# Rotary causal attention with LayerNorm and low-rank expert feed-forward layer

A Trainium2 kernel in raw Bass, and a series of changes to it. Each change is traced through the code, then its result is given.

The kernel runs three blocks: `project_block` makes rotated q and k, split into three bf16 parts, and v; `attention_block` computes causal softmax attention; `ffn_block` applies the output projection, normalisation and the feed-forward part. In attention, 16 groups of four heads go through `body(g, r, k, on)`, each with the twelve entries of `STEPS`. While group g is scored, the row maxima of groups g + 1 and g + 2 are computed in the order of `MSTEPS`, combined, transposed, negated, split by the Pool engine into `m_parts` and loaded as three extra rows of `q_sb`. Most attention buffers are rings of three or four slots. Every engine has its own instruction stream, and counting semaphores such as `st_done`, `exp_done`, `max_done`, `pv_done` and `evac_done` order the streams.

## The inputs

The reference program's inputs, by name, type and shape:

~~~text
L0_attn_hidden_states: float32 [2, 1024, 512]
L0_attn_qkv_w: float32 [512, 1536]
L0_attn_qkv_b: float32 [1536]
L0_attn_out_w: float32 [512, 512]
L0_attn_out_b: float32 [512]
L0_ffn_W: float32 [512, 512]
L0_ffn_b: float32 [512]
L0_ffn_A: float32 [512, 32]
L0_ffn_Bmat: float32 [32, 512]
L0_ffn_LiMEs: float32 [8, 32]
~~~

## The kernel

This version passes the check below. Parts that the changes do not touch are left out, as marked.

~~~python
import concourse.bass as bass
from concourse import mybir
from contextlib import ExitStack
F32, F32R, BF16 = mybir.dt.float32, mybir.dt.float32r, mybir.dt.bfloat16
ALU, ACT, AX = mybir.AluOpType, mybir.ActivationFunctionType, mybir.AxisListType
RMAX = bass.bass_isa.ReduceOp.max
P = 128
BATCH, SEQ, EMB, HEADS = 2, 1024, 512, 32
TOKENS = BATCH * SEQ
DIM = EMB // HEADS
HALF = DIM // 2
KT = EMB // P
HG = 4
GROUPS = BATCH * HEADS // HG
CHUNK = 512
PARTS = 3
ROWS = 6 * DIM
MASK = -66504.0
SCALE = DIM ** -0.5
LN_EPS = 1e-5
TILES = SEQ // P
RING = 3
EXPERTS, RANK = 8, 32
SCALING = 16.0 / RANK
FFN = EMB + RANK
FH = FFN // 2
RC = 2 * P
RCHUNKS = TOKENS // RC
STEPS = [(j, h) for j in range(TILES) for h in range(2) if 512 * (h + 1) > P * j]
NS = len(STEPS)
MSTEPS = [(7, 0), (7, 1), (6, 1), (6, 0), (5, 1), (5, 0), (4, 1), (4, 0), (3, 0), (2, 0), (1, 0), (0, 0)]
LEAD = 7
LAG = 2
PRING = 4
M_STEP = NS - LEAD + 1
LAST_0 = max(s for s, (j, h) in enumerate(STEPS) if h == 0)
DIAG = [s for s, (j, h) in enumerate(STEPS) if P * j >= 512 * h]
Q_PARTS = [0, 0, 0, 1, 1, 2]
K_PARTS = [0, 1, 2, 0, 1, 0]
def q_range(s):
    j, h = STEPS[s]
    return max(P * j, 512 * h), 512 * (h + 1)
def project_block(nc, t, qk_scratch, v_all):
    xT, wqkv, bqk, bv, cos, sin2 = t["xT"], t["wqkv"], t["bqk"], t["bv"], t["cos"], t["sin2"]
    with ExitStack() as ctx:
        sb = lambda n, s, d=F32: ctx.enter_context(nc.sbuf_tensor(n, s, d))
        sem = lambda n: ctx.enter_context(nc.semaphore(n))
# ... lines 48 to 63 left out
        pair_ps = [ctx.enter_context(nc.psum_tensor(f"pair_ps{i}", [P, 2, 512], F32)) for i in range(2)]
        v_ps = [ctx.enter_context(nc.psum_tensor(f"v_ps{i}", [P, 512], F32)) for i in range(2)]
        w_loaded = [sem(f"w_loaded{i}") for i in range(3)]
        x_loaded, tables_loaded = sem("x_loaded"), sem("tables_loaded")
        w_hi_done, w_lo_done = sem("w_hi_done"), sem("w_lo_done")
        x_hi_done, x_lo_done = sem("x_hi_done"), sem("x_lo_done")
        pair_done, v_done = sem("pair_done"), sem("v_done")
        pair_free, v_free = sem("pair_free"), sem("v_free")
        ab_ready, cos_done, sin_done = sem("ab_ready"), sem("cos_done"), sem("sin_done")
        rot_done, hi_done, rest_done = sem("rot_done"), sem("hi_done"), sem("rest_done")
        mid_done, lo_done = sem("mid_done"), sem("lo_done")
        ab_free = sem("ab_free")
        stored = [sem(f"stored{i}") for i in range(2)]
        sp_gate = sem("sp_gate")
        block = ctx.enter_context(nc.Block())
        STORES = 2 * PARTS * 16
        @block.sync
        def _(sp):
            sp.dma_start(w_raw[0][:, :, :], wqkv[:, :, 0:512]).then_inc(w_loaded[0], 16)
            sp.dma_start(x_raw[:, :, :], xT[:, :, 0:CHUNK]).then_inc(x_loaded, 16)
            sp.dma_start(qk_bias[:, :], bqk).then_inc(tables_loaded, 16)
            sp.dma_start(cos_t[:, :], cos).then_inc(tables_loaded, 16)
            sp.dma_start(sin_t[:, :, :], sin2).then_inc(tables_loaded, 16)
            sp.dma_start(w_raw[1][:, :, :], wqkv[:, :, 512:1024]).then_inc(w_loaded[1], 16)
            sp.dma_start(v_bias[:, :], bv.partition_broadcast(P)).then_inc(tables_loaded, 16)
            sp.wait_ge(w_lo_done, 1)
            sp.dma_start(w_raw[0][:, :, :], wqkv[:, :, 1024:1536]).then_inc(w_loaded[2], 16)
            with sp.Fori(0, BATCH) as b:
                for c in range(2):
                    n = 2 * b + c
                    sp.wait_ge(x_hi_done, n + 1)
                    sp.wait_ge(x_lo_done, n + 1)
                    sp.sem_inc(sp_gate, 1)
                    nxt = (2 * b + 1) * CHUNK if c == 0 else (2 - 2 * b) * CHUNK
                    sp.dma_start(x_raw[:, :, :], xT[:, :, bass.ds(nxt, CHUNK)]).then_inc(x_loaded, 16)
                    for p in range(4):
                        m = 8 * b + 4 * c + p
                        sp.wait_ge(lo_done, m + 1)
                        for part in range(PARTS):
                            for half in range(2):
                                dst = qk_scratch[p // 2][bass.ds(8 * b + 4 * (p % 2), 4), part,
                                                         32 * half:32 * half + 32, c * CHUNK:(c + 1) * CHUNK]
                                src = parts[p % 2][:, part, half, :]
                                sp.dma_start(dst, src).then_inc(stored[p % 2], 16)
            for i in range(2):
                sp.wait_ge(stored[i], STORES * 4 * BATCH + 1)
            sp.wait_ge(x_loaded, 16 * 5)
        @block.scalar
        def _(act):
            for i in range(2):
                act.sem_inc(stored[i], 1)
            act.sem_inc(pair_free, 2)
            def split_w(i):
                act.wait_ge(w_loaded[i], 16)
                act.activation(w_hi[:, :, 512 * i:512 * i + 512], w_raw[i % 2][:, :, :], ACT.Copy).then_inc(w_hi_done, 1)
            split_w(0)
            act.wait_ge(x_loaded, 16)
            act.activation(x_hi[0][:, :, :], x_raw[:, :, :], ACT.Copy).then_inc(x_hi_done, 1)
            split_w(1)
            split_w(2)
            act.wait_ge(tables_loaded, 64)
            with act.Fori(0, BATCH) as b:
                for c in range(2):
                    for p in range(5):
                        m = 8 * b + 4 * c + p
                        if p < 4:
                            act.wait_ge(pair_done, m + 1)
                            act.wait_ge(ab_free, 2 * m + 2)
                            for half in range(2):
                                act.activation(ab[p % 2][:, half, :], pair_ps[p % 2][:, half, :], ACT.Identity,
                                               bias=qk_bias[:, 2 * p + half:2 * p + half + 1]).then_inc(ab_ready, 1)
                            act.wait_ge(ab_ready, 2 * m + 2)
                            act.sem_inc(pair_free, 1)
                        if p > 0:
                            act.wait_ge(rest_done, m)
                            act.activation(parts[(p - 1) % 2][:, 1], rest[:, :, :], ACT.Copy).then_inc(mid_done, 1)
                        if p < 4:
                            act.wait_ge(rot_done, m + 1)
                            act.wait_ge(stored[p % 2], STORES * (4 * b + 2 * c + p // 2) + 1)
                            act.activation(parts[p % 2][:, 0], rotated[p % 2][:, :, :], ACT.Copy).then_inc(hi_done, 1)
                    act.wait_ge(x_loaded, 16 * (2 * b + c) + 32)
                    act.activation(x_hi[1 - c][:, :, :], x_raw[:, :, :], ACT.Copy).then_inc(x_hi_done, 1)
        @block.vector
        def _(dve):
# ... lines 148 to 194 left out
        def _(pool):
            pool.wait_ge(tables_loaded, 64)
            with pool.Fori(0, BATCH) as b:
                for c in range(2):
                    for p in range(4):
                        m = 8 * b + 4 * c + p
                        pool.wait_ge(ab_ready, 2 * m + 2)
                        pool.wait_ge(cos_done, m + 1)
                        for half in range(2):
                            pool.tensor_tensor(with_sin[p % 2][:, half, :], ab[p % 2][:, 1 - half, :],
                                               sin_t[:, half, c * CHUNK:(c + 1) * CHUNK], ALU.mult).then_inc(sin_done, 1)
                        pool.wait_ge(sin_done, 2 * m + 2)
                        pool.sem_inc(ab_free, 1)
        @block.tensor
        def _(pe):
            with pe.Fori(0, BATCH) as b:
                for c in range(2):
                    pe.wait_ge(x_lo_done, 2 * b + c + 1)
                    terms = ((x_hi[c], w_hi), (x_lo[c], w_hi), (x_hi[c], w_lo))
                    for p in range(4):
                        m = 8 * b + 4 * c + p
                        pe.wait_ge(w_lo_done, p // 2 + 1)
                        pe.wait_ge(pair_free, m + 1)
                        for half in range(2):
                            w0 = P * (2 * p + half)
                            for i, (xs, ws) in enumerate(terms):
                                for k in range(KT):
                                    last = pe.matmul(pair_ps[p % 2][:, half, :], ws[:, k, w0:w0 + P], xs[:, k, :],
                                                     start=(i + k == 0), stop=(i == 2 and k == KT - 1))
                        last.then_inc(pair_done, 1)
                    pe.wait_ge(w_lo_done, 3)
                    for v in range(4):
                        pe.wait_ge(v_free, 8 * b + 4 * c + v + 1)
                        for i, (xs, ws) in enumerate(terms):
                            for k in range(KT):
                                last = pe.matmul(v_ps[v % 2][:, :], xs[:, k, P * v:P * v + P], ws[:, k, 2 * EMB:3 * EMB],
                                                 start=(i + k == 0), stop=(i == 2 and k == KT - 1))
                        last.then_inc(v_done, 1)
def attention_block(nc, t, qk_scratch, v_all, ctx_scratch, sum_scratch, ident, wts):
    with ExitStack() as ctx:
        sb = lambda n, s, d=F32: ctx.enter_context(nc.sbuf_tensor(n, s, d))
        sem = lambda n: ctx.enter_context(nc.semaphore(n))
        NR = ROWS + PARTS
        q_sb = [sb(f"q_sb{i}", [P, HG, SEQ], BF16) for i in range(RING)]
        k_sb = [sb(f"k_sb{i}", [P, HG, SEQ], BF16) for i in range(RING)]
        v_sb = [sb(f"v_sb{i}", [P, TILES, HG, 32]) for i in range(RING)]
        probs = [sb(f"probs{i}", [P, HG, 512]) for i in range(PRING)]
        ctx_sb = [sb(f"ctx_sb{i}", [P, SEQ]) for i in range(RING)]
        mask = sb("mask", [P, 512])
        scratch = [sb(f"scratch{i}", [P, 512], BF16) for i in range(3)]
        mx_a = [sb(f"mx_a{i}", [P, HG, TILES]) for i in range(RING)]
        mx_b = sb("mx_b", [P, HG, TILES // 2])
        neg = sb("neg", [32, P])
        neg_rest = sb("neg_rest", [32, P])
        m_parts = [sb(f"m_parts{i}", [32, PARTS, P], BF16) for i in range(RING)]
        w_raw = [sb("o_raw", [P, KT, EMB]), sb("f_raw", [P, KT, FFN])]
        st_ps = [ctx.enter_context(nc.psum_tensor(f"st_ps{i}", [P, 512], F32)) for i in range(3)]
        mx_ps = [ctx.enter_context(nc.psum_tensor(f"mx_ps{i}", [P, 512], F32)) for i in range(3)]
        o_ps = ctx.enter_context(nc.psum_tensor("o_ps", [P, 2, 512], F32))
        loaded = [sem(f"loaded{i}") for i in range(RING)]
        m_row = [sem(f"m_row{i}") for i in range(RING)]
        ctx_stored = [sem(f"ctx_stored{i}") for i in range(RING)]
        st_done, exp_done, mask_done, pv_done = sem("st_done"), sem("exp_done"), sem("mask_done"), sem("pv_done")
        mx_done, max_done, comb_done = sem("mx_done"), sem("max_done"), sem("comb_done")
        m_split, m_rest = sem("m_split"), sem("m_rest")
        v_staged, evac_done, const_done, mask_set = sem("v_staged"), sem("evac_done"), sem("const_done"), sem("mask_set")
        dve_gate, pool_gate = sem("dve_gate"), sem("pool_gate")
        fw_loaded, fw_hi, fw_lo = sem("fw_loaded"), sem("fw_hi"), sem("fw_lo")
        block = ctx.enter_context(nc.Block())
        LOADS = 9 * 16
        STORES = 5 * 16
        G0, G1 = 1, 13
        def turns(eng, body, first, last):
# ... lines 268 to 272 left out
            for g in range(G1, last):
                body(g, g % RING, g // RING, lambda d, g=g: 0 <= g + d < GROUPS)
        def turn(r, k, d):
            return k + ((r + d) // RING + 1)
        def mx_unit(g, s, h, extra=0):
# ... lines 278 to 285 left out
        def m_unit(g, r, on):
            extra = -1 if on(2) else -5
            return mx_unit(g, M_STEP, 0, extra), mx_bank(g, r, M_STEP, 0, extra)
        def span(g, n=1):
            return slice(g, g + n) if isinstance(g, int) else bass.ds(g, n)
        @block.sync
        def _(sp):
            sp.dma_start(w_raw[0][:, :, :], t["wo"]).then_inc(fw_loaded, 16)
            sp.dma_start(w_raw[1][:, :, :], t["wf"]).then_inc(fw_loaded, 16)
            def load(g, slot):
                qs, ks = qk_scratch
                src = lambda s, part: s[span(g), part, :, :]\
                    .rearrange("o (r h) t -> (o r) h t", h=HG)
                for i, part in enumerate(Q_PARTS):
                    sp.dma_start(q_sb[slot][DIM * i:DIM * i + DIM, :, :], src(qs, part)).then_inc(loaded[slot], 16)
                for lo, n in ((0, 3), (3, 2), (5, 1)):
                    s = ks[span(g), 0:n, :, :].rearrange("o a (r h) t -> (o a r) h t", h=HG)
                    sp.dma_start(k_sb[slot][DIM * lo:DIM * (lo + n), :, :], s).then_inc(loaded[slot], 16)
            def body(g, r, k, on):
                if on(2):
                    if on(-1):
                        sp.wait_ge(st_done, 4 * NS * g)
                    load(g + 2, (r + 2) % RING)
                if on(-1):
                    slot = (r - 1) % RING
                    sp.wait_ge(evac_done, 2 * g)
                    for h in range(HG):
                        sp.dma_start(ctx_scratch[span(g - 1), h, :, :].rearrange("o d t -> (o d) t"),
                                     ctx_sb[slot][32 * h:32 * h + DIM, :]).then_inc(ctx_stored[slot], 16)
                    sp.dma_start(sum_scratch[span(g - 1), :, :].rearrange("o h t -> (o h) t"),
                                 ctx_sb[slot][DIM:P:32, :]).then_inc(ctx_stored[slot], 16)
                if on(1):
                    slot = (r + 1) % RING
                    sp.wait_ge(m_split, g + 2)
                    for part in range(PARTS):
                        sp.dma_start(q_sb[slot][ROWS + part:ROWS + part + 1, :, :].rearrange("o h (i q) -> o (h i) q", q=P),
                                     m_parts[slot][:, part, :]).then_inc(m_row[slot], 16)
            turns(sp, body, -2, GROUPS + 1)
            for slot in range(RING):
                sp.wait_ge(ctx_stored[slot], STORES * len(range(slot, GROUPS, RING)) + 1)
        @block.gpsimd
        def _(pool):
            for i in range(RING):
                pool.memset(k_sb[i][ROWS:ROWS + PARTS, :, :], 1.0).then_inc(const_done, 1)
                pool.wait_ge(const_done, 2 * i + 1)
                pool.memset(v_sb[i][:, :, :, DIM:32], 1.0).then_inc(const_done, 1)
                pool.wait_ge(const_done, 2 * i + 2)
            pool.memset(ident[:, :], 0.0).then_inc(mask_set, 1)
            pool.wait_ge(mask_set, 1)
            pool.affine_select(out=ident[:, :], in_=ident[:, :], compare_op=ALU.not_equal, fill=1.0, base=0,
                               pattern=[[-1, P]], channel_multiplier=1).then_inc(const_done, 1)
            pool.memset(mask[:, :], 0.0).then_inc(mask_set, 1)
            pool.wait_ge(mask_set, 2)
            pool.affine_select(out=mask[:, 512 - P:512], in_=mask[:, 512 - P:512], compare_op=ALU.is_ge,
                               fill=MASK / SCALE, base=0, pattern=[[-1, P]], channel_multiplier=1).then_inc(const_done, 1)
            for i, (hi, lo) in enumerate(wts):
                pool.wait_ge(fw_hi, i + 1)
                pool.tensor_tensor(lo[:, :, :], w_raw[i][:, :, :], hi[:, :, :].bitcast(F32), ALU.subtract)\
                    .then_inc(fw_lo, 1)
            def body(g, r, k, on):
                for s in range(NS):
                    if s == 0 and on(1):
                        if on(-1):
                            pool.wait_ge(st_done, 4 * NS * (g - 1) + (4 * LAG + 1))
                        src = v_all[:, span(g + 1), :, :].rearrange("p o j (h d) -> p (o j) h d", h=HG)
                        pool.sem_inc(pool_gate, 1)
                        pool.tensor_copy(v_sb[(r + 1) % RING][:, :, :, 0:DIM], src).then_inc(v_staged, 1)
                    if s in DIAG and on(0):
                        for h in range(HG):
                            pool.wait_ge(exp_done, 4 * NS * g + (4 * s + h + 1))
                            pool.sem_inc(pool_gate, 1)
                            blk = probs[s % PRING][:, h, 0:P]
                            pool.affine_select(out=blk, in_=blk, compare_op=ALU.is_ge, fill=0.0, base=0,
                                               pattern=[[1, P]], channel_multiplier=-1).then_inc(mask_done, 1)
                    if s == M_STEP + 1 and on(1):
                        slot = (r + 1) % RING
                        pool.wait_ge(max_done, m_unit(g, r, on)[0] + 1)
                        if on(-1):
                            pool.wait_ge(st_done, 4 * NS * (g - 1) + 1)
                        pool.sem_inc(pool_gate, 1)
                        pool.tensor_copy(m_parts[slot][:, 0, :], neg[:, :]).then_inc(m_rest, 1)
                        pool.wait_ge(m_rest, 3 * g + 4)
                        pool.tensor_tensor(neg_rest[:, :], neg[:, :], m_parts[slot][:, 0, :], ALU.subtract).then_inc(m_rest, 1)
                        pool.wait_ge(m_rest, 3 * g + 5)
                        pool.sem_inc(pool_gate, 1)
                        pool.tensor_copy(m_parts[slot][:, 1, :], neg_rest[:, :]).then_inc(m_rest, 1)
                        pool.wait_ge(m_rest, 3 * g + 6)
                        pool.tensor_tensor(m_parts[slot][:, 2, :], neg_rest[:, :], m_parts[slot][:, 1, :],
                                           ALU.subtract).then_inc(m_split, 1)
            turns(pool, body, -1, GROUPS)
        @block.scalar
        def _(act):
            for i in range(RING):
                act.sem_inc(ctx_stored[i], 1)
            act.wait_ge(fw_loaded, 32)
            for i, (hi, lo) in enumerate(wts):
                act.activation(hi[:, :, :], w_raw[i][:, :, :], ACT.Copy).then_inc(fw_hi, 1)
            def body(g, r, k, on):
                for s in range(NS):
                    if s == LAG and on(-1):
                        act.wait_ge(pv_done, NS * g)
                        act.activation(ctx_sb[(r - 1) % RING][:, 512:], o_ps[:, 1, :], ACT.Copy).then_inc(evac_done, 1)
                    if s == NS - 1 and on(0):
                        act.wait_ge(pv_done, NS * g + (LAST_0 + 1))
                        if not (isinstance(g, int) and g < RING):
                            act.wait_ge(ctx_stored[r], STORES * k + 1)
                        act.activation(ctx_sb[r][:, 0:512], o_ps[:, 0, :], ACT.Copy).then_inc(evac_done, 1)
                    if on(0):
                        lo, hi = q_range(s)
                        w = hi - lo
                        for h in range(HG):
                            act.wait_ge(st_done, 4 * NS * g + (4 * s + h + 1))
                            if h == 0 and (on(-1) or s >= PRING):
                                act.wait_ge(pv_done, NS * g + (s - PRING + 1))
                            act.activation(probs[s % PRING][:, h, 0:w], st_ps[(4 * s + h) % 3][:, 0:w], ACT.Exp,
                                           scale=SCALE).then_inc(exp_done, 1)
            turns(act, body, -1, GROUPS + 1)
        @block.vector
        def _(dve):
            dve.wait_ge(const_done, 2 * RING + 2)
            def body(g, r, k, on):
                for s in range(NS):
                    if s == M_STEP and on(1):
                        n, bank = m_unit(g, r, on)
                        dve.wait_ge(mx_done, n + 1)
                        if on(0):
                            dve.wait_ge(m_split, g + 1)
                        dve.tensor_scalar(neg[:, :], mx_ps[bank][0:32, 0:P], -1.0, None, ALU.mult).then_inc(max_done, 1)
                    if s == NS - LEAD and on(1):
                        dve.wait_ge(max_done, mx_unit(g, s - 1, HG - 1) + 1)
                        a = mx_a[(r + 1) % RING][:, :, TILES // 2:TILES]
                        dve.tensor_tensor(a, a, mx_b[:, :, :], ALU.max).then_inc(comb_done, 1)
                    d, ms = (1, s + LEAD) if s < NS - LEAD else (2, s + LEAD - NS)
                    if not on(d):
                        continue
                    i, half = MSTEPS[ms]
                    w = min(P * (i + 1) - 512 * half, 512)
                    diag = 512 * half + w == P * (i + 1)
                    for h in range(HG):
                        dve.wait_ge(mx_done, mx_unit(g, s, h) + 1)
                        bank = mx_bank(g, r, s, h)
                        slot = (r + d) % RING
                        dst = mx_a[slot][:, h, i:i + 1] if half == 0 else mx_b[:, h, i - 4:i - 3]
                        if diag:
                            dve.sem_inc(dve_gate, 1)
                            dve.tensor_tensor_reduce(out=scratch[bank][:, 0:w], in0=mx_ps[bank][:, 0:w], in1=mask[:, 512 - w:512],
                                                     scale=1.0, scalar=-3.0e38, op0=ALU.add, op1=ALU.max,
                                                     accum_out=dst).then_inc(max_done, 1)
                        else:
                            dve.reduce_max(dst, mx_ps[bank][:, 0:w], axis=AX.X).then_inc(max_done, 1)
            turns(dve, body, -2, GROUPS - 1)
        @block.tensor
        def _(pe):
            pe.wait_ge(const_done, 2 * RING + 2)
            def score(g, r, s, h):
                j, half = STEPS[s]
                lo, hi = q_range(s)
                bank = st_ps[(4 * s + h) % 3]
                if not (isinstance(g, int) and g == 0 and 4 * s + h < 3):
                    pe.wait_ge(exp_done, 4 * NS * g + (4 * s + h - 2))
                pe.matmul(bank[:, 0:hi - lo], k_sb[r][0:NR, h, P * j:P * j + P], q_sb[r][0:NR, h, lo:hi],
                          start=True, stop=True).then_inc(st_done, 1)
            def maxima(slot, unit, bank, ms, h):
                i, half = MSTEPS[ms]
                lo, hi = 512 * half, min(P * (i + 1), 512 * (half + 1))
                if not (isinstance(unit, int) and unit < 3):
                    pe.wait_ge(max_done, unit - 2)
                pe.matmul(mx_ps[bank][:, 0:hi - lo], q_sb[slot][0:ROWS, h, P * i:P * i + P],
                          k_sb[slot][0:ROWS, h, lo:hi], start=True, stop=True).then_inc(mx_done, 1)
            def values(g, r, s):
                j, half = STEPS[s]
                lo, hi = q_range(s)
                if s == 0:
                    pe.wait_ge(v_staged, g + 1)
                if j == 0 and not (isinstance(g, int) and g == 0):
                    pe.wait_ge(evac_done, 2 * g - 1 + half)
                if s in DIAG:
                    pe.wait_ge(mask_done, 4 * len(DIAG) * g + 4 * (DIAG.index(s) + 1))
                else:
                    pe.wait_ge(exp_done, 4 * NS * g + 4 * (s + 1))
                for h in range(HG):
                    last = pe.matmul(o_ps[32 * h:32 * h + 32, half, lo - 512 * half:hi - 512 * half],
                                     v_sb[r][:, j, h, :], probs[s % PRING][:, h, 0:hi - lo],
                                     start=(j == 0), stop=(j == (3 if half == 0 else 7)))
                last.then_inc(pv_done, 1)
            def body(g, r, k, on):
                for s in range(NS):
                    d, ms = (1, s + LEAD) if s < NS - LEAD else (2, s + LEAD - NS)
                    if s == 0 and on(0):
                        pe.wait_ge(m_row[r], 16 * PARTS * turn(r, k, 0))
                    if ms == 0 and on(d):
                        pe.wait_ge(loaded[(r + d) % RING], LOADS * turn(r, k, d))
                    if s == M_STEP and on(1):
                        unit, bank = m_unit(g, r, on)
                        pe.wait_ge(comb_done, g + 2)
                        pe.wait_ge(max_done, unit - 2)
                        pe.transpose(mx_ps[bank][0:32, 0:P], mx_a[(r + 1) % RING][:, :, :].rearrange("p h i -> p (h i)"),
                                     ident[:, :]).then_inc(mx_done, 1)
                    for h in range(HG):
                        if on(0):
                            score(g, r, s, h)
                        if on(d):
                            maxima((r + d) % RING, mx_unit(g, s, h), mx_bank(g, r, s, h), ms, h)
                    if s >= LAG and on(0):
                        values(g, r, s - LAG)
                    if s < LAG and on(-1):
                        values(g - 1, (r - 1) % RING, s - LAG + NS)
            turns(pe, body, -2, GROUPS + 1)
def ffn_block(nc, t, v_all, ctx_scratch, sum_scratch, recip_scratch, ident, wts, out):
    (o_hi, o_lo), (f_hi, f_lo) = wts
    with ExitStack() as ctx:
        sb = lambda n, s, d=F32: ctx.enter_context(nc.sbuf_tensor(n, s, d))
        sem = lambda n: ctx.enter_context(nc.semaphore(n))
# ... lines 499 to 528 left out
        a_ps = [ctx.enter_context(nc.psum_tensor(f"a_ps{i}", [P, 512], F32)) for i in range(2)]
        t_ps = [ctx.enter_context(nc.psum_tensor(f"t_ps{i}", [P, 512], F32)) for i in range(2)]
        f_ps = [ctx.enter_context(nc.psum_tensor(f"f_ps{i}", [P, 2, 512], F32)) for i in range(2)]
# ... lines 532 to 535 left out
        a_done, y_done, bn_done, mv_done = sem("a_done"), sem("y_done"), sem("bn_done"), sem("mv_done")
        std_done, rstd_done, shift_done, n1_done = sem("std_done"), sem("rstd_done"), sem("shift_done"), sem("n1_done")
        xb_done, nb_done = sem("xb_done"), sem("nb_done")
        t_done, nh_done, nl_done = sem("t_done"), sem("nh_done"), sem("nl_done")
        f_done, r_done = sem("f_done"), sem("r_done")
        chain, peak_done, reduced = sem("chain"), sem("peak_done"), sem("reduced")
        e_in, e_out = sem("e_in"), sem("e_out")
        zh_done, zp_ready, zt_done, zpt_done = sem("zh_done"), sem("zp_ready"), sem("zt_done"), sem("zpt_done")
        b_hi, b_ready = sem("b_hi"), sem("b_ready")
        d_done, dve_gate = sem("d_done"), sem("dve_gate3")
        out_stored = [sem(f"out_stored{i}") for i in range(2)]
        block = ctx.enter_context(nc.Block())
        CL = (2 * KT + 1) * 16
        T0, T1 = 1, RCHUNKS - 1
        def turns(eng, body):
            for c in range(-1, T0):
                body(c, c % 2, c // 2, lambda d, c=c: 0 <= c + d < RCHUNKS)
            with eng.Fori(0, (T1 - T0) // 2) as it:
                for c in (T0, T0 + 1):
                    body(2 * it + c, c % 2, it + c // 2, lambda d: True)
            for c in range(T1, RCHUNKS + 1):
                body(c, c % 2, c // 2, lambda d, c=c: 0 <= c + d < RCHUNKS)
        span = lambda c, n=1: slice(c, c + n) if isinstance(c, int) else bass.ds(c, n)
        def d_bank(i):
            return a_ps[i][:, :] if i < 2 else f_ps[i - 2][:, 0, :]
        @block.sync
        def _(sp):
            flat = sum_scratch.rearrange("(b g) h t -> b (g h t)", b=BATCH).rearrange("b (p f) -> p b f", p=P)
            sp.dma_start(sums[:, :, :], flat).then_inc(sums_in, 16)
            sp.dma_start(o_bias[:, :], t["bo"].partition_broadcast(P)).then_inc(consts_in, 16)
            sp.dma_start(f_bias[:, :], t["bf"].partition_broadcast(P)).then_inc(consts_in, 16)
            sp.dma_start(lm[:, :, :], t["limes"].partition_broadcast(P).rearrange("p (e r) -> p e r", e=EXPERTS))\
                .then_inc(consts_in, 16)
            for i in range(3):
                sp.dma_start(b_raw[RANK * i:RANK * i + RANK, :], t["bmat"]).then_inc(consts_in, 16)
            sp.wait_ge(recip_done, 1)
            sp.dma_start(recip_scratch.rearrange("b h t -> b (h t)").rearrange("b (p f) -> p b f", p=P),
                         recips[:, :, :]).then_inc(recip_out, 16)
            sp.wait_ge(recip_out, 16)
            with sp.Fori(0, BATCH) as b:
                with sp.Fori(0, RCHUNKS // BATCH // 2) as v:
                    for p in range(2):
                        c = 4 * b + 2 * v + p
                        sp.wait_ge(cn_done, c + 1)
                        sp.wait_ge(xb_done, c + 1)
                        ts = bass.ds(2 * RC * v + RC * p, RC)
                        for blk in range(KT):
                            src = ctx_scratch[bass.ds(8 * b + 2 * blk, 2), :, :, ts]
                            sp.dma_start(ctx_raw[p][:, blk, :], src.rearrange("o h d t -> (o h d) t")).then_inc(c_loaded[p], 16)
                            src = recip_scratch[bass.ds(b, 1), 8 * blk:8 * blk + 8, ts].rearrange("o h t -> (o h) t")
                            sp.dma_start(recip_b[p][:, blk, :],
                                         src.unsqueeze(1).to_broadcast([8, DIM, RC])).then_inc(c_loaded[p], 16)
                        sp.dma_start(x_rows[p][:, :, :], t["x"][bass.ds(c, 1), :, :].rearrange("o p (a e) -> (o p) a e", a=2))\
                            .then_inc(c_loaded[p], 16)
            with sp.Fori(0, RCHUNKS // 2) as it:
                for p in range(2):
                    sp.wait_ge(n1_done, 4 * it + (2 * RCHUNKS + 2 * p + 2))
                    sp.dma_start(out[bass.ds(2 * it + p, 1), :, :].rearrange("o p (a e) -> (o p) a e", a=2), n1[p][:, :, :])\
                        .then_inc(out_stored[p], 16)
            for p in range(2):
                sp.wait_ge(out_stored[p], 16 * RCHUNKS // 2 + 1)
        @block.gpsimd
        def _(pool):
            pool.sem_inc(xb_done, 2)
            pool.wait_ge(consts_in, 96)
            def body(c, p, k, on):
                if on(1):
                    q = 1 - p
                    pool.wait_ge(c_loaded[q], CL * (k + ((p + 1) // 2 + 1)))
                    if on(-1):
                        pool.wait_ge(y_done, 2 * c)
                    for a in range(2):
                        ins = pool.tensor_tensor(x_bias[q][:, a, :], x_rows[q][:, a, :], o_bias[:, :], ALU.add)
                    ins.then_inc(xb_done, 1)
                if on(0):
                    pool.wait_ge(n1_done, 2 * c + 2)
                    pool.wait_ge(r_done, 7 * c + 7)
                    for a in range(2):
                        ins = pool.tensor_tensor(n1_bias[p][:, a, :], n1[p][:, a, :], f_bias[:, :], ALU.add)
                    ins.then_inc(nb_done, 1)
            turns(pool, body)
            pool.wait_ge(peak_done, 2)
            pool.partition_all_reduce(peak_all[:, :], peak[:, :], P, RMAX).then_inc(reduced, 1)
            pool.wait_ge(zh_done, 1)
            for i in (0, 2):
                pool.tensor_copy(zp_parts[:, :, i, :], zp_hi[:, :, :].bitcast(F32)).then_inc(zp_ready, 1)
        @block.scalar
        def _(act):
            for i in range(2):
                act.sem_inc(out_stored[i], 1)
            act.wait_ge(consts_in, 96)
            act.activation(b_parts[:, :], b_raw[:, :], ACT.Copy).then_inc(b_hi, 1)
            def normalise(c, p):
                act.wait_ge(mv_done, 2 * c + 2)
                act.wait_ge(eps_set, 1)
                act.activation(std[:, :], mv[:, :, 1], ACT.Sqrt, bias=eps[:, 0:1]).then_inc(std_done, 1)
                act.wait_ge(shift_done, c + 1)
                for a in range(2):
                    act.activation(n1[p][:, a, :], y_sb[p][:, a, :], ACT.Identity, scale=rstd[:, a:a + 1],
                                   bias=shift[:, a:a + 1]).then_inc(n1_done, 1)
            def body(c, p, k, on):
                if on(-1):
                    for a in range(2):
                        act.wait_ge(t_done, 2 * c + (a - 1))
                        act.activation(nt_hi[a][:, :, :], t_ps[a][:, :].rearrange("p (k q) -> p k q", k=KT), ACT.Copy)\
                            .then_inc(nh_done, 1)
                if on(1):
                    act.wait_ge(cn_done, c + 4)
                    act.activation(ctx_hi[1 - p][:, :, :, :], ctx_n[:, :, :, :], ACT.Copy).then_inc(ch_done, 1)
                if on(0):
                    normalise(c, p)
            turns(act, body)
            act.wait_ge(e_in, 1)
            act.activation(prob[:, :, :], logits[:, :, :], ACT.Exp).then_inc(e_out, 1)
            act.wait_ge(e_in, 2)
            act.activation(gate[:, :, :], logits[:, :, :], ACT.Exp, scale=-2.0).then_inc(e_out, 1)
            act.wait_ge(e_in, 3)
            act.activation(zp_hi[:, :, :], zp[:, :, :], ACT.Copy).then_inc(zh_done, 1)
            for i in range(RCHUNKS // 2):
                act.wait_ge(zt_done, i + 1)
                act.activation(zpt[:, 4 * i:4 * i + 4, :], t_ps[i % 2][0:3 * RANK, :].rearrange("p (j q) -> p j q", j=4),
                               ACT.Copy).then_inc(zpt_done, 1)
            with act.Fori(0, RCHUNKS // 2) as it:
                for p in range(2):
                    act.wait_ge(out_stored[p], 16 * it + 1)
                    normalise(2 * it + (RCHUNKS + p), p)
        @block.vector
        def _(dve):
            links = [0]
            def link(ins):
                links[0] += 1
                ins.then_inc(chain, 1)
                dve.wait_ge(chain, links[0])
            dve.sem_inc(cn_done, 2)
            dve.sem_inc(r_done, 14)
            dve.memset(eps[:, :], LN_EPS).then_inc(eps_set, 1)
            dve.wait_ge(b_hi, 1)
            dve.tensor_tensor(b_parts[2 * RANK:, :], b_raw[2 * RANK:, :], b_parts[2 * RANK:, :].bitcast(F32),
                              ALU.subtract).then_inc(b_ready, 1)
            dve.wait_ge(sums_in, 16)
            dve.reciprocal(recips[:, :, :], sums[:, :, :]).then_inc(recip_done, 1)
            def statistics(c):
                for a in range(2):
                    dve.wait_ge(bn_done, 2 * c + (a + 1))
                    dve.sem_inc(dve_gate, 1)
                    dve.bn_aggr(mv[:, a, :], bn[:, a, :]).then_inc(mv_done, 1)
                dve.wait_ge(std_done, c + 1)
                dve.reciprocal(rstd[:, :], std[:, :]).then_inc(rstd_done, 1)
                dve.wait_ge(rstd_done, c + 1)
                dve.scalar_tensor_tensor(out=shift[:, :], in0=mv[:, :, 0], scalar=-1.0, in1=rstd[:, :], op0=ALU.mult,
                                         op1=ALU.mult).then_inc(shift_done, 1)
            def body(c, p, k, on):
                if on(-1):
                    for a in range(2):
# ... lines 690 to 732 left out
            link(dve.tensor_reduce(d_sl[:, :, :], big[:, :, :].rearrange("p c (e r) -> p c e r", e=EXPERTS), AX.X, ALU.add))
            dve.tensor_reduce(peak[:, 0:1], h_sl[:, :, :], AX.XY, ALU.max, apply_absolute_value=True).then_inc(peak_done, 1)
            dve.tensor_reduce(peak[:, 1:2], d_sl[:, :, :], AX.XY, ALU.max, apply_absolute_value=True).then_inc(peak_done, 1)
            dve.wait_ge(reduced, 1)
            link(dve.tensor_scalar(coef[:, :], peak_all[:, :], 1e-6, None, ALU.max))
# ... lines 738 to 773 left out
            with dve.Fori(0, RCHUNKS // 2) as it:
                for p in range(2):
                    c = 2 * it + (RCHUNKS + p)
                    for a in range(2):
                        bank = d_bank(2 * p + a)
                        dve.wait_ge(d_done, 4 * it + (2 * p + a + 1))
                        dve.tensor_tensor(y_sb[p][:, a, :], bank, res[:, bass.ds(2 * it + p, 1), a, :]
                                          .rearrange("p o e -> p (o e)"), ALU.add).then_inc(y_done, 1)
# ... lines 782 to 785 left out
        def _(pe):
# ... lines 787 to 792 left out
            def body(c, p, k, on):
                if on(-1):
                    q = 1 - p
                    for a in range(2):
                        pe.wait_ge(n1_done, 2 * c + (a - 1))
                        for kk in range(KT):
                            last = pe.transpose(t_ps[a][:, P * kk:P * kk + P], n1[q][:, a, P * kk:P * kk + P], ident[:, :])
                        last.then_inc(t_done, 1)
                if on(0):
                    pe.wait_ge(cl_done, c + 1)
                    for a in range(2):
                        hi = lambda kk: ctx_hi[p][:, kk, a, :]
                        lo = lambda kk: ctx_lo[p][:, kk, a, :]
                        split_product(a_ps[a][:, :], ((hi, o_hi), (lo, o_hi), (hi, o_lo))).then_inc(a_done, 1)
                if on(-1):
                    for a in range(2):
                        pe.wait_ge(nl_done, 2 * c + (a - 1))
                        pe.wait_ge(r_done, 7 * c + (4 * a + 3))
                        hi = lambda kk: nt_hi[a][:, kk, :]
                        lo = lambda kk: nt_lo[a][:, kk, :]
                        for half in range(2):
                            last = split_product(f_ps[a][:, half, 0:FH], ((hi, f_hi), (lo, f_hi), (hi, f_lo)), FH, FH * half)
                        last.then_inc(f_done, 1)
# ... lines 816 to 825 left out
            for n in range(2 * RCHUNKS):
                pe.wait_ge(zpt_done, n // 4 + 1)
                if n >= 4:
                    pe.wait_ge(y_done, 2 * RCHUNKS + n - 3)
                pe.matmul(d_bank(n % 4), zpt[:, n, :], b_parts[:, :], start=True, stop=True).then_inc(d_done, 1)
def build(nc, t, out):
    with ExitStack() as ctx:
        dram = lambda n, s, d: nc.dram_tensor(n, s, d, kind="Internal").ap()
# ... lines 834 to 837 left out
        sb = lambda c, n, s, d: c.enter_context(nc.sbuf_tensor(n, s, d))
# ... lines 839 to 846 left out
def kernel(L0_attn_hidden_states, L0_attn_qkv_w, L0_attn_qkv_b, L0_attn_out_w, L0_attn_out_b, L0_ffn_W, L0_ffn_b,
# ... lines 848 to 872 left out
    t = {n: nc.dram_tensor(n, a.shape, mybir.dt.from_np(a.dtype), kind="ExternalInput").ap() for n, a in arrays.items()}
    out = nc.dram_tensor("out", (RCHUNKS, P, 2 * EMB), F32, kind="ExternalOutput").ap()
# ... lines 875 to 878 left out
~~~

## The check

Each version is built for the chip and then run in the instruction-level simulator with its race detector on. The run must end, and the outputs must be finite and agree with the reference within bounds. A version can fail by a data race (a PSUM bank conflict among them), a semaphore race, a deadlock, NaN or inf, wrong values, a read of memory that it has not written, or a refusal by the build. The simulator fills memory that was never written with NaN and refuses most reads of bytes that still belong to an earlier tile.

## Change 1, to the kernel above

~~~diff
--- before.py
+++ after.py
@@ -28,12 +28,11 @@
 RCHUNKS = TOKENS // RC
 STEPS = [(j, h) for j in range(TILES) for h in range(2) if 512 * (h + 1) > P * j]
 NS = len(STEPS)
-MSTEPS = [(7, 0), (7, 1), (6, 1), (6, 0), (5, 1), (5, 0), (4, 1), (4, 0), (3, 0), (2, 0), (1, 0), (0, 0)]
-LEAD = 7
+MSTEPS = [(7, 0), (5, 1), (7, 1), (6, 1), (4, 1), (6, 0), (2, 0), (5, 0), (4, 0), (1, 0), (3, 0), (0, 0)]
+LEAD = 5
 LAG = 2
 PRING = 4
 M_STEP = NS - LEAD + 1
-LAST_0 = max(s for s, (j, h) in enumerate(STEPS) if h == 0)
 DIAG = [s for s, (j, h) in enumerate(STEPS) if P * j >= 512 * h]
 Q_PARTS = [0, 0, 0, 1, 1, 2]
 K_PARTS = [0, 1, 2, 0, 1, 0]
@@ -308,7 +307,7 @@
                     load(g + 2, (r + 2) % RING)
                 if on(-1):
                     slot = (r - 1) % RING
-                    sp.wait_ge(evac_done, 2 * g)
+                    sp.wait_ge(evac_done, g)
                     for h in range(HG):
                         sp.dma_start(ctx_scratch[span(g - 1), h, :, :].rearrange("o d t -> (o d) t"),
                                      ctx_sb[slot][32 * h:32 * h + DIM, :]).then_inc(ctx_stored[slot], 16)
@@ -357,7 +356,7 @@
                             blk = probs[s % PRING][:, h, 0:P]
                             pool.affine_select(out=blk, in_=blk, compare_op=ALU.is_ge, fill=0.0, base=0,
                                                pattern=[[1, P]], channel_multiplier=-1).then_inc(mask_done, 1)
-                    if s == M_STEP + 1 and on(1):
+                    if s == 9 and on(1):
                         slot = (r + 1) % RING
                         pool.wait_ge(max_done, m_unit(g, r, on)[0] + 1)
                         if on(-1):
@@ -383,13 +382,12 @@
             def body(g, r, k, on):
                 for s in range(NS):
                     if s == LAG and on(-1):
+                        slot = (r - 1) % RING
                         act.wait_ge(pv_done, NS * g)
-                        act.activation(ctx_sb[(r - 1) % RING][:, 512:], o_ps[:, 1, :], ACT.Copy).then_inc(evac_done, 1)
-                    if s == NS - 1 and on(0):
-                        act.wait_ge(pv_done, NS * g + (LAST_0 + 1))
-                        if not (isinstance(g, int) and g < RING):
-                            act.wait_ge(ctx_stored[r], STORES * k + 1)
-                        act.activation(ctx_sb[r][:, 0:512], o_ps[:, 0, :], ACT.Copy).then_inc(evac_done, 1)
+                        if not (isinstance(g, int) and g < 4):
+                            act.wait_ge(ctx_stored[slot], STORES * turn(r, k, -4) + 1)
+                        act.activation(ctx_sb[slot][:, :], o_ps[:, :, :].rearrange("p a q -> p (a q)"), ACT.Copy)\
+                            .then_inc(evac_done, 1)
                     if on(0):
                         lo, hi = q_range(s)
                         w = hi - lo
@@ -455,10 +453,11 @@
             def values(g, r, s):
                 j, half = STEPS[s]
                 lo, hi = q_range(s)
-                if s == 0:
-                    pe.wait_ge(v_staged, g + 1)
-                if j == 0 and not (isinstance(g, int) and g == 0):
-                    pe.wait_ge(evac_done, 2 * g - 1 + half)
+                if j == 0:
+                    if half == 0:
+                        pe.wait_ge(v_staged, g + 1)
+                        if not (isinstance(g, int) and g == 0):
+                            pe.wait_ge(evac_done, g)
                 if s in DIAG:
                     pe.wait_ge(mask_done, 4 * len(DIAG) * g + 4 * (DIAG.index(s) + 1))
                 else:
~~~

The change reorders MSTEPS, lowers LEAD to 5, fixes the m_parts split at step 9, and replaces the two evacuations of o_ps per group by one, with the evac_done and ctx_stored waits rewritten. Two things are to be checked: whether every evac_done and ctx_stored wait matches one evacuation per group, and whether each mx_b write follows the tensor_tensor that combines the previous group's maxima.

`NS` is 12. In body g the scalar engine evacuates group g - 1 once, at `s == LAG`, behind `act.wait_ge(pv_done, NS * g)`; the last of those counts comes from step 1 of the tensor engine's body g, ahead of its own wait in step 2. `evac_done` thus reaches g with groups 0 to g - 1 out, the number that `sp.wait_ge(evac_done, g)` and `pe.wait_ge(evac_done, g)` name, and one instruction empties both halves. Slot `(r - 1) % RING` last served group g - 4. Each group adds `STORES` = 80, and `STORES * turn(r, k, -4) + 1` is 81 at g = 4 and only the initial 1 for a loop-held g of 1 to 3.

The combine runs at `s == NS - LEAD`, step 7. `MSTEPS` entry 0, (7, 0), writes `mx_a`; entry 1, (5, 1), is the first to write `mx_b`, at step 8, which is `M_STEP`. There the vector engine first waits for the transpose, issued behind `pe.wait_ge(comb_done, g + 2)`. The combine has finished with `mx_b` by then.

Verdict: it passes the check.

Result: the version passed the check.

## Change 2, on top of change 1

~~~diff
--- before.py
+++ after.py
@@ -28,7 +28,7 @@
 RCHUNKS = TOKENS // RC
 STEPS = [(j, h) for j in range(TILES) for h in range(2) if 512 * (h + 1) > P * j]
 NS = len(STEPS)
-MSTEPS = [(7, 0), (5, 1), (7, 1), (6, 1), (4, 1), (6, 0), (2, 0), (5, 0), (4, 0), (1, 0), (3, 0), (0, 0)]
+MSTEPS = [(7, 0), (7, 1), (6, 1), (6, 0), (5, 1), (5, 0), (4, 1), (4, 0), (3, 0), (2, 0), (1, 0), (0, 0)]
 LEAD = 5
 LAG = 2
 PRING = 4
@@ -240,7 +240,7 @@
         probs = [sb(f"probs{i}", [P, HG, 512]) for i in range(PRING)]
         ctx_sb = [sb(f"ctx_sb{i}", [P, SEQ]) for i in range(RING)]
         mask = sb("mask", [P, 512])
-        scratch = [sb(f"scratch{i}", [P, 512], BF16) for i in range(3)]
+        scratch = sb("scratch", [P, 512], BF16)
         mx_a = [sb(f"mx_a{i}", [P, HG, TILES]) for i in range(RING)]
         mx_b = sb("mx_b", [P, HG, TILES // 2])
         neg = sb("neg", [32, P])
@@ -426,7 +426,7 @@
                         dst = mx_a[slot][:, h, i:i + 1] if half == 0 else mx_b[:, h, i - 4:i - 3]
                         if diag:
                             dve.sem_inc(dve_gate, 1)
-                            dve.tensor_tensor_reduce(out=scratch[bank][:, 0:w], in0=mx_ps[bank][:, 0:w], in1=mask[:, 512 - w:512],
+                            dve.tensor_tensor_reduce(out=scratch[:, 0:w], in0=mx_ps[bank][:, 0:w], in1=mask[:, 512 - w:512],
                                                      scale=1.0, scalar=-3.0e38, op0=ALU.add, op1=ALU.max,
                                                      accum_out=dst).then_inc(max_done, 1)
                         else:
~~~

The change puts MSTEPS back in its earlier order with LEAD at 5, and replaces the three scratch buffers by one that every diagonal tensor_tensor_reduce writes. Two things are to be checked: whether consecutive tensor_tensor_reduce writes to scratch are ordered to the race detector's satisfaction, and whether the MSTEPS order keeps each mx_b write behind the combine that reads the previous group's maxima.

The vector engine starts unit u behind its matmul's `mx_done`, and that matmul waited with `pe.wait_ge(max_done, unit - 2)`, so the reductions known to be complete end at u - 3. In the version it starts from, `scratch[bank]` had one buffer per `mx_ps` bank, reused every third unit. In body -2 only `on(2)` holds: step 7 reduces (7, 0) with four `reduce_max`, units 0 to 3, and step 8 reduces the diagonal (7, 1). Head 0 is unit 4 and head 1 is unit 5. Head 1 is ordered behind units 0 to 2, yet both heads write `scratch[:, 0:512]`. `dve.sem_inc(dve_gate, 1)` waits for nothing, and the Trainium skill, page "VectorE: DVE Perf Modes", says the drain between two ops is no data fence.

The `mx_b` place holds: (7, 1) sits at `M_STEP` 8, behind the transpose and so behind `comb_done`. The maxima go to separate `dst` columns and `scratch` is a by-product, so no result depends on it; under the check's detector, two writes of `scratch` are unordered.

Verdict: it fails with a data race.

Result: the version failed with a data race.

~~~text
RaceCondition: Single-core race (core 0)
WRITE(scratch) without proper synchronization with prior op WRITE(scratch) which is DVE instruction #93, but this WRITE is only synchronized with DVE instructions through #91.
Prior Instruction I-3679 : DVE TENSOR_TENSOR_REDUCE_ADD_MAX out=[dt.bfloat16@scratch_set:[[512, 128], [1, 512]], dt.float32@mx_b_set+3:[[16, 128], [1, 1]]] in=[dt.float32@mx_ps1_set:[[512, 128], [1, 512]], dt.float32@mask_set:[[512, 128], [1, 512]], -300000000000000000000000000000000000000, 1] isa_opcode=174 verify=True op_name=TENSOR_TENSOR_REDUCE_ADD_MAX rd1_en=True subdim=0 shape=CustomDveShape.TTSS imm2=0.0 row=1 perf_max=0 stateful=False 
[cut]
~~~

## Change 3, to the kernel above

~~~diff
--- before.py
+++ after.py
@@ -29,7 +29,7 @@
 STEPS = [(j, h) for j in range(TILES) for h in range(2) if 512 * (h + 1) > P * j]
 NS = len(STEPS)
 MSTEPS = [(7, 0), (7, 1), (6, 1), (6, 0), (5, 1), (5, 0), (4, 1), (4, 0), (3, 0), (2, 0), (1, 0), (0, 0)]
-LEAD = 7
+LEAD = 5
 LAG = 2
 PRING = 4
 M_STEP = NS - LEAD + 1
@@ -308,7 +308,7 @@
                     load(g + 2, (r + 2) % RING)
                 if on(-1):
                     slot = (r - 1) % RING
-                    sp.wait_ge(evac_done, 2 * g)
+                    sp.wait_ge(evac_done, g)
                     for h in range(HG):
                         sp.dma_start(ctx_scratch[span(g - 1), h, :, :].rearrange("o d t -> (o d) t"),
                                      ctx_sb[slot][32 * h:32 * h + DIM, :]).then_inc(ctx_stored[slot], 16)
~~~

The change lowers LEAD from 7 to 5 and makes the sync engine wait for evac_done at g instead of 2 * g before it stores ctx_sb. Two things are to be checked: whether evac_done at g implies that both halves of ctx_sb[slot] for group g - 1 are written, and whether the mx_unit, M_STEP and max_done counts stay consistent at the new LEAD.

Two instructions per group still raise `evac_done`: the write of `ctx_sb[r][:, 0:512]` at `s == NS - 1`, and that of `ctx_sb[(r - 1) % RING][:, 512:]` at `s == LAG` of the next body. Group 0 brings the count to 1, then to 2. In body 1 the sync engine stores group 0 behind `sp.wait_ge(evac_done, g)`, threshold 1, which the first half alone meets. The store reads rows of `ctx_sb[0]` over all 1024 columns.

The new `LEAD` puts the combine at step 7, `M_STEP` at 8 and the split at 9; transpose and `neg` write take their number from the same `m_unit`, so that place holds. The split does move from step 7 to 9, and with it `m_row[1]`, for which group 1's scores wait. The scalar engine writes `ctx_sb[0][:, 512:]` only after eight exps of group 1, while no wait in front of the store asks for a score of group 1: `st_done` at 48 is group 0's last. The store reads columns 512 to 1023 before this block has written them, in bytes that still belong to a tensor of the earlier block.

Verdict: it reads memory that it has not written, or goes out of bounds.

Result: the version read memory that it had not written, or went out of bounds.

~~~text
RuntimeError: Attempt to read data for sbuf tensor ctx_sb0 (id: 48) accessed memory that's potentially conflicting with
  - with_cos (line 46, 
~~~

## Change 4, to the kernel above

~~~diff
--- before.py
+++ after.py
@@ -455,10 +455,11 @@
             def values(g, r, s):
                 j, half = STEPS[s]
                 lo, hi = q_range(s)
-                if s == 0:
-                    pe.wait_ge(v_staged, g + 1)
-                if j == 0 and not (isinstance(g, int) and g == 0):
-                    pe.wait_ge(evac_done, 2 * g - 1 + half)
+                if j == 0:
+                    if half == 0:
+                        pe.wait_ge(v_staged, g + 1)
+                        if not (isinstance(g, int) and g == 0):
+                            pe.wait_ge(evac_done, g)
                 if s in DIAG:
                     pe.wait_ge(mask_done, 4 * len(DIAG) * g + 4 * (DIAG.index(s) + 1))
                 else:
@@ -542,7 +543,7 @@
         e_in, e_out = sem("e_in"), sem("e_out")
         zh_done, zp_ready, zt_done, zpt_done = sem("zh_done"), sem("zp_ready"), sem("zt_done"), sem("zpt_done")
         b_hi, b_ready = sem("b_hi"), sem("b_ready")
-        d_done, dve_gate = sem("d_done"), sem("dve_gate3")
+        d_done, s_done, out_done = sem("d_done"), sem("s_done"), sem("out_done")
         out_stored = [sem(f"out_stored{i}") for i in range(2)]
         block = ctx.enter_context(nc.Block())
         CL = (2 * KT + 1) * 16
@@ -677,7 +678,6 @@
             def statistics(c):
                 for a in range(2):
                     dve.wait_ge(bn_done, 2 * c + (a + 1))
-                    dve.sem_inc(dve_gate, 1)
                     dve.bn_aggr(mv[:, a, :], bn[:, a, :]).then_inc(mv_done, 1)
                 dve.wait_ge(std_done, c + 1)
                 dve.reciprocal(rstd[:, :], std[:, :]).then_inc(rstd_done, 1)
~~~

The change makes values wait for evac_done at g once per group, at half 0, and in ffn_block removes dve_gate with its increment before bn_aggr and declares s_done and out_done. Two things are to be checked: whether that evac_done count implies that both halves of o_ps are evacuated before being overwritten, and whether bn_aggr can directly follow its bn_done wait without the sem_inc.

Evacuations still come twice per group, so `evac_done` at g is a weak count: at g = 2 it covers group 0 alone. `values(g, r, 0)`, however, runs in step 2 of body g, after that step's four `score` calls. The one for h = 3 waits for `exp_done` at 48g + 9, the exp of group g, step 2, head 0. On the scalar engine that exp stands behind the `s == LAG` evacuation of `o_ps[:, 1, :]` for group g - 1, and further behind that group's `o_ps[:, 0, :]` at step 11. The Trainium skill, page "PSUM — Partial Sum Buffer", calls the ScalarE queue strict FIFO. Both halves are therefore out before group g writes either, and half 1 follows in step 3.

`bn_aggr` keeps `dve.wait_ge(bn_done, 2 * c + (a + 1))`, the line that orders its read of `bn`. The deleted increment held nothing. In the same function, `dve.reciprocal(rstd[:, :], std[:, :])` already follows the loop-dependent `dve.wait_ge(std_done, c + 1)` directly. Declaring `s_done` and `out_done` only reserves two semaphores.

Verdict: it passes the check.

Result: the version passed the check.

## Change 5, to the kernel above

~~~diff
--- before.py
+++ after.py
@@ -308,7 +308,7 @@
                     load(g + 2, (r + 2) % RING)
                 if on(-1):
                     slot = (r - 1) % RING
-                    sp.wait_ge(evac_done, 2 * g)
+                    sp.wait_ge(evac_done, g)
                     for h in range(HG):
                         sp.dma_start(ctx_scratch[span(g - 1), h, :, :].rearrange("o d t -> (o d) t"),
                                      ctx_sb[slot][32 * h:32 * h + DIM, :]).then_inc(ctx_stored[slot], 16)
~~~

The change makes the sync engine wait for evac_done at g instead of 2 * g before it stores ctx_sb to ctx_scratch and sum_scratch. Two things are to be checked: whether evac_done at g implies that both halves of ctx_sb[slot] for group g - 1 have been written, and whether the ctx_stored count still protects ctx_sb from being overwritten before its stores finish.

`evac_done` rises twice per group: `ctx_sb[r][:, 0:512]` is written at `s == NS - 1` of body g, and the `512:` half at `s == LAG` of body g + 1. Group g - 1 is complete at 2g. The store reads `ctx_sb[slot][32 * h:32 * h + DIM, :]`, all 1024 columns. At g = 1 the new threshold is 1, which half 0 of group 0 meets alone; half 1 comes in the scalar engine's body 1, at step 2.

The scalar engine awaits `ctx_stored` only in front of the `0:512` evacuation, at `STORES * k + 1`, so group 3 finds group 0's five stores finished. The `512:` evacuation has just `act.wait_ge(pv_done, NS * g)`; it was safe because the store started behind it. Now the store of `ctx_sb[0]` can be issued first, and neither `evac_done` at 1 nor `pv_done` at 12 puts the read and the write of columns 512 to 1023 in an order. A read that goes first takes unwritten columns, and the write lands under a transfer whose completion the write did not await. The two accesses to `ctx_sb[0]` race.

Verdict: it fails with a data race.

Result: the version failed with a data race.

~~~text
RaceCondition: Single-core race (core 0)
WRITE(ctx_sb0) without proper synchronization with prior op READ(ctx_sb0) that updates ctx_stored0 to 17, but this WRITE only waited on ctx_stored0 >= 0. The prior op is SDMA packets on HWDGE queue of SP (qSPDynamicHW) engines 0,1,2,3,4,5,6,7,8,9,10,11,12,13,14,15 (#152 on engine 0).
Prior Instruction I-1245 :  SP DMACopy out=[dt.float32@ctx_scratch_set:R[SP_tmp_1243][[1024, 16], [1, 1024]], R64[SP_bcreg1_lo:SP_bcreg1_hi]] in=[dt.float32@ctx_sb0_set:[[1024, 16], [1, 1024]], R64[SP_bcreg1_lo:SP_bcreg1_hi]] queue=qSPDynamicHW mode=Copy oob_is_err=True cce_op=AluOpType.bypass single_packet=False ant_dge_precooked=True  update:S[ctx_stored0]+=16
[cut]
~~~
